# A change to a kernel

A Trainium2 kernel in Tile. Each change is traced through the code before it is run; then its result is given, and at the end why.

## The inputs

From the reference program:

~~~python
kernel_name = 'mk_conv_seq_d1_conv_nchw384_a830e4'
def setup_inputs(seed: int = 0):
    np.random.seed(seed)
    _w = jnp.asarray
    def _rec_inputs():
        import jax
        import jax.numpy as jnp
        _gk = jax.random.key(seed)
        x = -0.0005058 + 1 * jax.random.normal(jax.random.fold_in(_gk, 1), (4, 384, 48, 48), jnp.float32)
        return x
    x = _rec_inputs()
    def _L0_conv_setup():
        import jax, jax.numpy as jnp
        import numpy as np
        from jax import lax
        DIM = 384
        NUM_HEADS = 8
        HEAD_DIM = DIM // NUM_HEADS
        KS = 7
        LN_EPS = 1e-06
        BN_EPS = 1e-05
        def _layernorm(t, g, b):
            mu = jnp.mean(t, axis=-1, keepdims=True)
            var = jnp.mean(jnp.square(t - mu), axis=-1, keepdims=True)
            return (t - mu) * lax.rsqrt(var + LN_EPS) * g + b
        key = jax.random.key(seed)
        ks = jax.random.split(key, 8)
        B, C, H, W = (4, DIM, 48, 48)
        x = jax.random.normal(ks[0], (B, C, H, W), dtype=jnp.float32)
        conv_w = jax.random.normal(ks[1], (C, 1, KS, KS), dtype=jnp.float32) * (1.0 / KS)
        bn_gamma = jnp.ones((C,), jnp.float32)
        bn_beta = jnp.zeros((C,), jnp.float32)
        bn_mean = jnp.zeros((C,), jnp.float32)
        bn_var = jnp.ones((C,), jnp.float32)
        ln_gamma = jnp.ones((C,), jnp.float32)
        ln_beta = jnp.zeros((C,), jnp.float32)
        qkv_w = jax.random.normal(ks[2], (3 * C, C), dtype=jnp.float32) * C ** (-0.5)
        qkv_b = jnp.zeros((3 * C,), jnp.float32)
        proj_w = jax.random.normal(ks[3], (C, C), dtype=jnp.float32) * C ** (-0.5)
        proj_b = jnp.zeros((C,), jnp.float32)
        return dict(x=x, conv_w=conv_w, bn_gamma=bn_gamma, bn_beta=bn_beta, bn_mean=bn_mean, bn_var=bn_var, ln_gamma=ln_gamma, ln_beta=ln_beta, qkv_w=qkv_w, qkv_b=qkv_b, proj_w=proj_w, proj_b=proj_b)
    _L0_conv_all = _L0_conv_setup()
    _L0_conv_in = {k: v for k, v in _L0_conv_all.items() if k in ('conv_w', 'bn_gamma', 'bn_beta', 'bn_mean', 'bn_var', 'ln_gamma', 'ln_beta', 'qkv_w', 'qkv_b', 'proj_w', 'proj_b', )}
    del _L0_conv_all
    return {
        "x": x,
        "L0_conv_conv_w": _L0_conv_in["conv_w"],
        "L0_conv_bn_gamma": _L0_conv_in["bn_gamma"],
        "L0_conv_bn_beta": _L0_conv_in["bn_beta"],
        "L0_conv_bn_mean": _L0_conv_in["bn_mean"],
        "L0_conv_bn_var": _L0_conv_in["bn_var"],
        "L0_conv_ln_gamma": _L0_conv_in["ln_gamma"],
        "L0_conv_ln_beta": _L0_conv_in["ln_beta"],
        "L0_conv_qkv_w": _L0_conv_in["qkv_w"],
        "L0_conv_qkv_b": _L0_conv_in["qkv_b"],
        "L0_conv_proj_w": _L0_conv_in["proj_w"],
        "L0_conv_proj_b": _L0_conv_in["proj_b"],
    }
~~~

## The kernel

This version passes the check below. Parts that the changes do not touch are left out, as marked.

~~~python
from collections import deque
from contextlib import ExitStack
import concourse.bass as bass
import concourse.tile as tile
from concourse import mybir
from concourse.masks import make_identity
from concourse._compat import with_exitstack
F32 = mybir.dt.float32
AF = mybir.ActivationFunctionType
ALU = mybir.AluOpType
AX = mybir.AxisListType
P = 128
NH = 8
HD = 48
KS = 7
LN_EPS = 1e-6
BN_EPS = 1e-5
SAFE = 1e15
RG = 8
BATCH = 6
NSLOT = 12
X_SLOT, OUT_SLOT, LN_SLOT = 3, 5, 9
def segments(a: bass.AP):
    heads = a[0:288].rearrange("(c h d) f -> h d c f", c=3, h=2)
    tails = a[288:384].rearrange("(h c r) f -> h r c f", h=2, c=3)
    return [(0, heads[0]), (48, tails[0]), (64, heads[1]), (112, tails[1])]
@with_exitstack
def unshifted_pass(
    ctx: ExitStack,
    tc: tile.TileContext,
    x: bass.AP,
# ... lines 32 to 35 left out
    qk_b: bass.AP,
    v_b: bass.AP,
    qkv_wT: bass.AP,
    proj_wT: bass.AP,
    proj_b: bass.AP,
    out: bass.AP,
    inside: bass.AP,
):
    nc = tc.nc
    B, C, N = x.shape
    W = 48
    H = N // W
    CC = C // P
    G = RG * W
    NG = N // G
    NB = G // P
    NP = NH // 2
    KB = N // P
    SCALE = float(HD) ** -0.5
    HA = HD + 1
    NT = B * NG
    PAD = KS // 2
    const = ctx.enter_context(tc.tile_pool(name="const", bufs=1))
    big = ctx.enter_context(tc.tile_pool(name="big", bufs=1))
    work = ctx.enter_context(tc.tile_pool(name="work", bufs=2))
    dram = ctx.enter_context(tc.tile_pool(name="dram", bufs=2, space=bass.MemoryType.DRAM))
    ps_r = ctx.enter_context(tc.tile_pool(name="ps_r", bufs=3, space=bass.MemoryType.PSUM))
    ps_o = ctx.enter_context(tc.tile_pool(name="ps_o", bufs=1, space=bass.MemoryType.PSUM))
    ps_m = ctx.enter_context(tc.tile_pool(name="ps_m", bufs=1, space=bass.MemoryType.PSUM))
    def ring():
        return ps_r.tile([P, 2, 512], F32, tag="r", name="r")
    def bank():
        return ps_m.tile([P, 512], F32, tag="m", name="m")
    def over_chunks(a):
        return a.rearrange("p (o g) -> p o g", o=1).to_broadcast([P, CC, G])
    def load_packed(dst, src):
        for p0, piece in segments(src):
            nc.sync.dma_start(out=dst[p0 : p0 + piece.shape[0]], in_=piece)
    xn = {}
    def load_x(b, g):
        t = big.tile([P, CC, G], F32, tag=f"xn{g}", name=f"xn{b}_{g}")
        load_packed(t, x[b, :, g * G : (g + 1) * G])
        xn[b, g] = t
    slabs = {}
    def load_slab(b, g):
        first, end = max(0, g * RG - PAD), min(H, (g + 1) * RG + PAD)
        t = work.tile([P, CC, (RG + 2 * PAD) * W], F32, tag="slab", name=f"slab{b}_{g}")
        load_packed(t[:, :, 0 : (end - first) * W], x[b, :, first * W : end * W])
        slabs[b, g] = (t, first, end)
    nc.scalar.preload_act_table_set("natural_log_exp_and_others")
    load_slab(0, 0)
    T0 = KS * KS
    table = dram.tile([C, T0 + 4], F32, tag="table", name="table", bufs=1)
    table2 = dram.tile([C, 4], F32, tag="table2", name="table2", bufs=1)
    by_part = table.rearrange("(c p) t -> p c t", p=P)
    by_part2 = table2.rearrange("(c p) t -> p c t", p=P)
    by_head2 = table2.rearrange("(h j d) t -> j d h t", j=2, d=HD)
    with nc.allow_non_contiguous_dma(reason="a few vectors, once"):
        nc.scalar.dma_start(out=by_part[:, :, 0:T0], in_=conv_w)
        for i in range(4):
            nc.scalar.dma_start(out=by_part[:, :, T0 + i], in_=bn[:, i])
        for i in range(2):
            nc.gpsimd.dma_start(out=by_part2[:, :, i], in_=ln[:, i])
            for j in range(2):
                nc.gpsimd.dma_start(out=by_head2[j, :, :, 2 + i], in_=qk_b[j, :, i])
    vec = const.tile([P, CC, T0 + 4], F32, tag="vec", name="vec")
    vec2 = const.tile([P, CC, 4], F32, tag="vec2", name="vec2")
    load_packed(vec, table)
    load_packed(vec2, table2)
    for g in range(NG):
        load_x(0, g)
    w_qk = const.tile([P, CC, 2, CC, P], F32, tag="w_qk", name="w_qk")
    w_v = const.tile([P, CC, C], F32, tag="w_v", name="w_v")
    w_o = const.tile([P, CC, C], F32, tag="w_o", name="w_o")
    staged = []
    for c in range(CC):
        st = work.tile([P, 2, C], F32, tag="pt", name="pt", bufs=9)
        for p0, piece in segments(qkv_wT[:, 0 : 2 * C]):
            nc.scalar.dma_start(
                out=st[p0 : p0 + piece.shape[0]].rearrange("p i f -> p (i f)"), in_=piece[:, c, :]
            )
        staged.append(st)
    for dst, src in ((w_v, qkv_wT[:, 2 * C :]), (w_o, proj_wT)):
        for p0, piece in segments(src):
            nc.scalar.dma_start(out=dst[p0 : p0 + piece.shape[0]], in_=piece)
    vb = const.tile([P, C], F32, tag="vb", name="vb")
    pb = const.tile([P, CC], F32, tag="pb", name="pb")
    nc.scalar.dma_start(out=vb, in_=v_b.to_broadcast([P, C]))
    nc.scalar.dma_start(out=pb, in_=proj_b)
    neg_half = const.tile([P, CC], F32, tag="neg_half", name="neg_half")
    nc.gpsimd.memset(neg_half, -0.5)
    mean_w = const.tile([P, P], F32, tag="mean_w", name="mean_w")
    nc.gpsimd.memset(mean_w, 1.0 / C)
    eps = const.tile([P, 1], F32, tag="eps", name="eps")
    nc.gpsimd.memset(eps, LN_EPS)
    inv = const.tile([P, CC], F32, tag="inv", name="inv")
    shift = const.tile([P, CC], F32, tag="shift", name="shift")
    cw = const.tile([P, CC, T0], F32, tag="cw", name="cw")
    gain, beta = vec2[:, :, 0], vec2[:, :, 1]
    nc.gpsimd.tensor_scalar_add(inv, vec[:, :, T0 + 3], BN_EPS)
    nc.gpsimd.tensor_tensor(inv, inv, neg_half, ALU.pow)
    nc.vector.tensor_mul(inv, inv, vec[:, :, T0])
    nc.vector.tensor_mul(shift, vec[:, :, T0 + 2], inv)
    nc.vector.tensor_sub(shift, vec[:, :, T0 + 1], shift)
    for c in range(CC):
        nc.vector.tensor_scalar(cw[:, c, :], vec[:, c, 0:T0], inv[:, c : c + 1], None, ALU.mult)
    taps = sorted(range(KS * KS), key=lambda t: t != KS * KS // 2)
    accs = {}
    def conv_ops(t):
        b, g = divmod(t, NG)
        if t + 1 < NT:
            load_slab(*divmod(t + 1, NG))
        slab, first, end = slabs.pop((b, g))
        acc = work.tile([P, CC, G], F32, tag="acc", name=f"acc{t}")
        accs[t] = acc
        for c in range(CC):
            img = slab[:, c, : (end - first) * W].rearrange("p (h w) -> p h w", w=W)
            a = acc[:, c, :].rearrange("p (h w) -> p h w", w=W)
            for tap in taps:
                dy, dx = tap // KS - PAD, tap % KS - PAD
                r0, r1 = max(g * RG, -dy), min((g + 1) * RG, H - dy)
                c0, c1 = max(0, -dx), min(W, W - dx)
                if r0 >= r1:
                    continue
                src = img[:, r0 + dy - first : r1 + dy - first, c0 + dx : c1 + dx]
                dst = a[:, r0 - g * RG : r1 - g * RG, c0:c1]
                weight = cw[:, c, tap : tap + 1]
                if tap == taps[0]:
                    nc.vector.tensor_scalar(
                        dst, src, weight, shift[:, c : c + 1], ALU.mult, ALU.add
                    )
                else:
                    nc.vector.scalar_tensor_tensor(dst, src, weight, dst, ALU.mult, ALU.add)
                yield
    points = []
    for t in range(NT):
        if t % NG == 0 and t:
            points += [("kv", t, g) for g in range(NG)]
        points += [("slot", t, s) for s in range(NSLOT)]
    share = {pt: [] for pt in points}
    at = 0
    for t in range(1, NT):
        due = points.index(("slot", t - 1, LN_SLOT))
        n = CC * KS * KS
        for i in range(n):
            share[points[at + i * (due - at) // n]].append(t)
        at = due
    streams = {}
    def convolve(point, half):
        mine = share[point]
        cut = (len(mine) + 1) // 2
        for t in mine[:cut] if half == 0 else mine[cut:]:
            if t not in streams:
                streams[t] = conv_ops(t)
            next(streams[t], None)
    def chunk_sum(src):
        s = work.tile([P, G], F32, tag="sum", name="sum")
        nc.vector.tensor_add(s, src[:, 0, :], src[:, 1, :])
        nc.vector.tensor_add(s, s, src[:, 2, :])
        return s
    def spread_mean(s):
        m = bank()
        nc.tensor.matmul(m[:, :G], lhsT=mean_w, rhs=s, start=True, stop=True)
        return m
    def centre(src, m):
        nc.vector.tensor_sub(src, src, over_chunks(m[:, :G]))
        sq = work.tile([P, CC, G], F32, tag="sq", name="sq", bufs=1)
        nc.scalar.activation(sq, src, AF.Square)
        return sq
    def inverse_root(m):
        y = work.tile([P, G], F32, tag="y", name="y", bufs=1)
        u = work.tile([P, G], F32, tag="u", name="u", bufs=1)
        nc.scalar.activation(u, m[:, :G], AF.Ln, bias=eps)
        nc.scalar.activation(y, u, AF.Exp, scale=-0.5)
        nc.scalar.activation(u, y, AF.Square)
        return y, u
    def newton(m, y, u):
        nc.vector.scalar_tensor_tensor(u, m[:, :G], eps, u, ALU.add, ALU.mult)
        nc.vector.scalar_tensor_tensor(u, u, -1.0, y, ALU.add, ALU.mult)
        nc.vector.scalar_tensor_tensor(y, u, -0.5, y, ALU.mult, ALU.add)
        return y
    def project(dst, weights, src, n=G):
        for c in range(CC):
            nc.tensor.matmul(dst, lhsT=weights(c), rhs=src(c), start=c == 0, stop=c == CC - 1)
    def gather_tails(dst, src):
        for c in range(CC):
            for r in (0, 64):
                nc.sync.dma_start(
                    out=dst[r + 16 * c : r + 16 * c + 16], in_=src[r + HD : r + 64, c, :]
                )
    keys, values = {}, {}
    def keys_values(b, g):
        src = xn[b, g]
        k = big.tile([P, CC, G], F32, tag=f"k{g}", name=f"k{b}_{g}")
        k3 = big.tile([P, G], F32, tag=f"kt{g}", name=f"kt{b}_{g}")
        v = big.tile([P, NB, NH, HA], F32, tag=f"v{g}", name=f"v{b}_{g}")
        nc.gpsimd.memset(v[:, :, :, HD:HA], 1.0)
        for u0 in range(0, CC + NB, 2):
            r = ring()
            for j in range(2):
                u = u0 + j
                if u < CC:
                    project(r[:, j, :G], lambda c: w_qk[:, c, 1, u, :], lambda c: src[:, c, :])
                else:
                    blk = u - CC
                    project(
                        r[:, j, :C],
                        lambda c: src[:, c, blk * P : (blk + 1) * P],
                        lambda c: w_v[:, c, :],
                    )
            for j in range(2):
                u = u0 + j
                if u < CC:
                    nc.scalar.activation(
                        k[:, u, :], r[:, j, :G], AF.Identity, bias=qkb[:, 1, u : u + 1]
                    )
                else:
                    nc.vector.tensor_add(
                        v[:, u - CC, :, 0:HD],
                        r[:, j, :C].rearrange("p (h d) -> p h d", d=HD),
                        vb.rearrange("p (h d) -> p h d", d=HD),
                    )
        gather_tails(k3, k)
        keys[b, g], values[b, g] = (k, k3), v
    qkb = const.tile([P, 2, CC], F32, tag="qkb", name="qkb")
    for c in range(CC):
        st = staged[c]
        heads = st[:, :, 0:288].rearrange("p i (c h d) -> p i c h d", h=2, d=HD)
        tails = st[:, :, 288:384].rearrange("p i (h c r) -> p i h c r", h=2, r=16)
        for h in range(2):
            nc.scalar.copy(w_qk[:, c, :, :, 64 * h : 64 * h + HD], heads[:, :, :, h, :])
            nc.scalar.copy(w_qk[:, c, :, :, 64 * h + HD : 64 * h + 64], tails[:, :, h, :, :])
    for i in range(2):
        m = bank()
        for u in range(CC):
            project(m[:, u : u + 1], lambda c: w_qk[:, c, i, u, :], lambda c: beta[:, c : c + 1])
        nc.vector.tensor_add(qkb[:, i, :], m[:, 0:CC], vec2[:, :, 2 + i])
    nc.vector.tensor_add(qkb[:, 0, :], qkb[:, 0, :], beta)
    m = bank()
    project(m[:, :C], lambda c: beta[:, c : c + 1].to_broadcast([P, P]), lambda c: w_v[:, c, :])
    nc.vector.tensor_add(vb, vb, m[:, :C])
    for c in range(CC):
        nc.scalar.mul(w_qk[:, c], w_qk[:, c], gain[:, c : c + 1])
        nc.scalar.mul(w_v[:, c], w_v[:, c], gain[:, c : c + 1])
    queries = {}
    def query_step(t, u):
        b, g = divmod(t, NG)
        if u == 0:
            q = work.tile([P, CC, G], F32, tag="q", name=f"q{t}")
            q3 = work.tile([P, G], F32, tag="qt", name=f"qt{t}")
            queries[t] = q, q3
        q = queries[t][0]
        m = bank()
        project(m[:, :G], lambda c: w_qk[:, c, 0, u, :], lambda c: xn[b, g][:, c, :])
        nc.scalar.activation(q[:, u, :], m[:, :G], AF.Identity, bias=qkb[:, 0, u : u + 1])
    def query_end(t, rs):
        acc = accs.pop(t)
        q, q3 = queries[t]
        nc.vector.tensor_mul(acc, acc, over_chunks(rs))
        for c in range(CC):
            nc.vector.scalar_tensor_tensor(
                q[:, c, :], acc[:, c, :], gain[:, c : c + 1], q[:, c, :], ALU.mult, ALU.add
            )
        gather_tails(q3, q)
    sums = ps_o.tile([P, 512], F32, tag="o", name="o")
    outputs = {}
    def pair_end(t, p):
        if p == 0:
            ao = work.tile([P, CC, G], F32, tag="ao", name=f"ao{t}")
            ao3 = work.tile([P, G], F32, tag="aot", name=f"aot{t}", bufs=1)
            den = dram.tile([NH, G], F32, tag="den", name=f"den{t}")
            outputs[t] = ao, ao3, den
        ao, ao3, den = outputs[t]
        dst = ao[:, p, :] if p < CC else ao3
        for j in range(2):
            r = 64 * j
            nc.scalar.copy(dst[r : r + HA], sums[r : r + HA, :G])
            nc.sync.dma_start(out=den[2 * p + j : 2 * p + j + 1], in_=dst[r + HD : r + HA])
        if p == NP - 1:
            for c in range(CC):
                for r in (0, 64):
                    nc.sync.dma_start(
                        out=ao[r + HD : r + 64, c, :], in_=ao3[r + 16 * c : r + 16 * c + 16]
                    )
    def divide(t):
        ao, ao3, den = outputs[t]
        few = NH * G // P
        rd = work.tile([P, few], F32, tag="rd", name="rd")
        rden = dram.tile([NH, G], F32, tag="rden", name=f"rden{t}")
        rb = work.tile([P, CC, G], F32, tag="rb", name="rb", bufs=1)
        flat = "h (k f) -> (h k) f"
        nc.sync.dma_start(out=rd, in_=den.rearrange(flat, f=few))
        nc.vector.reciprocal(rd, rd)
        nc.sync.dma_start(out=rden.rearrange(flat, f=few), in_=rd)
        for bound, op in ((SAFE, ALU.is_le), (1 / SAFE, ALU.is_ge)):
            nc.vector.scalar_tensor_tensor(inside, rd, bound, inside, op, ALU.mult)
        heads = rden[0:6].rearrange("(c h) n -> h c n", h=2)
        for j in range(2):
            r = 64 * j
            nc.sync.dma_start(
                out=rb[r : r + HD], in_=heads[j : j + 1].to_broadcast([HD, CC, G])
            )
            last = rden[6 + j : 7 + j].rearrange("o (x n) -> o x n", x=1)
            nc.sync.dma_start(out=rb[r + HD : r + 64], in_=last.to_broadcast([16, CC, G]))
        return rb
    residuals = {}
    def load_residual(t):
        b, g = divmod(t, NG)
        xr = work.tile([P, CC, G], F32, tag="xr", name=f"xr{t}", bufs=1)
        nc.sync.dma_start(
            out=xr, in_=x[b, :, g * G : (g + 1) * G].rearrange("(c p) n -> p c n", p=P)
        )
        residuals[t] = xr
    def output_step(t, co):
        b, g = divmod(t, NG)
        ao, xr = outputs[t][0], residuals[t]
        m = bank()
        project(m[:, :G], lambda c: w_o[:, c, co * P : (co + 1) * P], lambda c: ao[:, c, :])
        nc.vector.scalar_tensor_tensor(
            xr[:, co, :], m[:, :G], pb[:, co : co + 1], xr[:, co, :], ALU.add, ALU.add
        )
        nc.sync.dma_start(
            out=out[b, co * P : (co + 1) * P, g * G : (g + 1) * G], in_=xr[:, co, :]
        )
    weighing = []
    def scores(t, s):
        b = t // NG
        p, k0 = s // (KB // BATCH), s % (KB // BATCH) * BATCH
        q, q3 = queries[t]
        batch = []
        for kb in range(k0, k0 + BATCH):
            k, k3 = keys[b, kb // NB]
            blk = kb % NB
            r = ring()
            for j in range(2):
                rows = slice(64 * j, 64 * j + HD)
                kk, qq = (k[rows, p, :], q[rows, p, :]) if p < CC else (k3[rows], q3[rows])
                nc.tensor.matmul(
                    r[:, j, :G], lhsT=kk[:, blk * P : (blk + 1) * P], rhs=qq, start=True, stop=True
                )
            pt = work.tile([P, 2, G], F32, tag="pt", name="pt", bufs=9)
            nc.scalar.activation(pt, r[:, :, :G], AF.Exp, scale=SCALE)
            batch.append((kb, pt))
        weighing.append((t, p, batch))
    def weigh():
        t, p, batch = weighing.pop(0)
        for kb, pt in batch:
            for j in range(2):
                r = 64 * j
                nc.tensor.matmul(
                    sums[r : r + HA, :G],
                    lhsT=values[t // NG, kb // NB][:, kb % NB, 2 * p + j, :],
                    rhs=pt[:, j, :],
                    start=kb == 0,
                    stop=kb == KB - 1,
                )
        if batch[-1][0] == KB - 1:
            pair_end(t, p)
    first = conv_ops(0)
    for g in range(NG):
        src = xn[0, g]
        for _ in range(12):
            next(first, None)
        m = spread_mean(chunk_sum(src))
        sq = centre(src, m)
        for _ in range(12):
            next(first, None)
        m = spread_mean(chunk_sum(sq))
        rs = newton(m, *inverse_root(m))
        nc.vector.tensor_mul(src, src, over_chunks(rs))
        keys_values(0, g)
        if g == 0:
            for u in range(CC):
                query_step(0, u)
    for _ in first:
        pass
    m = spread_mean(chunk_sum(accs[0]))
    sq = centre(accs[0], m)
    m = spread_mean(chunk_sum(sq))
    query_end(0, newton(m, *inverse_root(m)))
    for t in range(NT):
        b, g = divmod(t, NG)
        if g == 0 and b:
            weigh()
            for gk in range(NG):
                convolve(("kv", t, gk), 0)
                keys_values(b, gk)
                convolve(("kv", t, gk), 1)
        following = t + 1 < NT
        coming = b + 1 < B
        held = {}
        for s in range(NSLOT):
            point = ("slot", t, s)
            scores(t, s)
            convolve(point, 0)
            if s == 0:
                if t:
                    load_residual(t - 1)
                if coming:
                    load_x(b + 1, g)
            if s < CC and following:
                query_step(t + 1, s)
            if s == X_SLOT and coming:
                held["m"] = spread_mean(held.pop("s"))
                held["sq"] = centre(xn[b + 1, g], held.pop("m"))
            if s == X_SLOT + 1 and coming:
                m = spread_mean(held.pop("s"))
                held["root"] = m, *inverse_root(m)
            if s in range(OUT_SLOT, OUT_SLOT + CC) and t:
                output_step(t - 1, s - OUT_SLOT)
            if s == LN_SLOT and following:
                held["m"] = spread_mean(held.pop("s"))
                held["sq"] = centre(accs[t + 1], held.pop("m"))
            if s == LN_SLOT + 1 and following:
                m = spread_mean(held.pop("s"))
                held["root"] = m, *inverse_root(m)
            if weighing[0][0] != t or s:
                weigh()
            convolve(point, 1)
            if s == 0 and t:
                held["rb"] = divide(t - 1)
            if s == X_SLOT - 1 and coming:
                held["s"] = chunk_sum(xn[b + 1, g])
            if s in (X_SLOT, LN_SLOT) and "sq" in held:
                held["s"] = chunk_sum(held.pop("sq"))
            if s == X_SLOT + 1 and coming:
                rs = newton(*held.pop("root"))
                nc.vector.tensor_mul(xn[b + 1, g], xn[b + 1, g], over_chunks(rs))
            if s == OUT_SLOT - 1 and t:
                ao = outputs[t - 1][0]
                nc.vector.tensor_mul(ao, ao, held.pop("rb"))
            if s == LN_SLOT - 1 and following:
                held["s"] = chunk_sum(accs[t + 1])
            if s == LN_SLOT + 1 and following:
                query_end(t + 1, newton(*held.pop("root")))
    weigh()
    load_residual(NT - 1)
    rb = divide(NT - 1)
    ao = outputs[NT - 1][0]
    nc.vector.tensor_mul(ao, ao, rb)
    for co in range(CC):
        output_step(NT - 1, co)
def conv_attention(tc: tile.TileContext, *args):
    nc = tc.nc
    few = NH * RG * 48 // P
    with tc.tile_pool(name="keep", bufs=1) as keep:
        inside = keep.tile([P, few], F32, tag="inside", name="inside")
        outside = keep.tile([P, few], F32, tag="outside", name="outside")
        ones = keep.tile([P, 1], F32, tag="ones_col", name="ones_col")
        total = keep.tile([1, 1], F32, tag="total", name="total")
        flag = keep.tile([1, 1], mybir.dt.int32, tag="flag", name="flag")
        nc.vector.memset(inside, 1.0)
        nc.vector.memset(ones, 1.0)
        unshifted_pass(tc, *args, inside)
        nc.vector.tensor_scalar(outside, inside, 0.5, None, ALU.is_lt)
        with tc.tile_pool(name="ps_f", bufs=1, space=bass.MemoryType.PSUM) as ps_f:
            count = ps_f.tile([1, few], F32, tag="count", name="count")
            nc.tensor.matmul(count, lhsT=ones, rhs=outside, start=True, stop=True)
            nc.vector.tensor_reduce(total, count, AX.X, ALU.add)
        nc.vector.tensor_copy(flag, total)
        n_outside = nc.values_load(flag[0:1, 0:1])
        with tc.If(n_outside > 0):
            shifted_pass(tc, *args)
@with_exitstack
def shifted_pass(
    ctx: ExitStack,
    tc: tile.TileContext,
    x: bass.AP,
# ... lines 504 to 513 left out
):
    nc = tc.nc
    B, C, N = x.shape
    W = 48
    H = N // W
    CC = C // P
    G = RG * W
    NG = N // G
    NB = G // P
    NP = NH // 2
    KB = N // P
    SCALE = float(HD) ** -0.5
    HA = HD + 1
    KP = 64 + HA
    const = ctx.enter_context(tc.tile_pool(name="const", bufs=1))
    work = ctx.enter_context(tc.tile_pool(name="work", bufs=2))
    kv = ctx.enter_context(tc.tile_pool(name="kv", bufs=NG + 1))
    ps_s = ctx.enter_context(tc.tile_pool(name="ps_s", bufs=2, space=bass.MemoryType.PSUM))
    ps_o = ctx.enter_context(tc.tile_pool(name="ps_o", bufs=1, space=bass.MemoryType.PSUM))
    ps_m = ctx.enter_context(tc.tile_pool(name="ps_m", bufs=3, space=bass.MemoryType.PSUM))
    def psum():
        return ps_m.tile([P, 512], F32, tag="m", name="pm")
    x_tiles = {}
    def load_x(b):
        t = const.tile([P, CC, N], F32, tag="x", name=f"x{b}")
        for c in range(CC):
            nc.sync.dma_start(out=t[:, c, :], in_=x[b, c * P : (c + 1) * P, :])
        x_tiles[b] = t
    load_x(0)
    ident = const.tile([P, P], F32, tag="ident", name="ident")
    make_identity(nc, ident)
    neg_half = const.tile([P, NB], F32, tag="neg_half", name="neg_half")
    nc.gpsimd.memset(neg_half, -0.5)
    def load(name, src, shape):
        t = const.tile(shape, F32, tag=name, name=name)
        nc.scalar.dma_start(out=t, in_=src)
        return t
    cw = load("cw", conv_w, [P, CC, KS * KS])
    bn_sb = load("bn_sb", bn, [P, 4, CC])
    ln_sb = load("ln_sb", ln, [P, 2, CC])
    pb = load("pb", proj_b, [P, CC])
    vb = load("vb", v_b.to_broadcast([P, C]), [P, C])
    ln_p = const.tile([P, 2, NP], F32, tag="ln_p", name="ln_p")
    qkb = const.tile([P, 2, NP], F32, tag="qkb", name="qkb")
    nc.gpsimd.memset(ln_p, 0.0)
    nc.gpsimd.memset(qkb, 0.0)
    ones = const.tile([1, NP], F32, tag="ones", name="ones")
# ... lines 561 to 567 left out
    w_qk = const.tile([P, CC, 2, NH, 64], F32, tag="w_qk", name="w_qk")
    w_v = const.tile([P, CC, C], F32, tag="w_v", name="w_v")
    w_o = const.tile([P, CC, C], F32, tag="w_o", name="w_o")
# ... lines 571 to 580 left out
    inv = const.tile([P, CC], F32, tag="inv", name="inv")
    shift = const.tile([P, CC], F32, tag="shift", name="shift")
# ... lines 583 to 589 left out
    def normalized(src, dst):
        xt = work.tile([P, NB, C], F32, tag="xt", name="xt")
        st = work.tile([P, NB, nc.vector.BN_STATS_DIM], F32, tag="st", name="st")
        mv = work.tile([P, NB, nc.vector.BN_AGGR_DIM], F32, tag="mv", name="mv")
        rs = work.tile([P, NB], F32, tag="rs", name="rs")
# ... lines 595 to 618 left out
    def x_normalized(b, g):
        xs = x_tiles[b]
        kept = {}
        def dst(xt, blk):
            kept["xn"] = xt
            return xt[:, blk, :].rearrange("p (h d) -> p h d", d=HD)
# ... lines 625 to 627 left out
        xnT = work.tile([P, CC, G], F32, tag="xnT", name="xnT")
# ... lines 629 to 642 left out
        return xnT
    def pair_projection(xnT, which, p, dst):
        ps = psum()
        for c in range(CC):
            nc.tensor.matmul(
                ps[:, :G],
                lhsT=w_qk[:, c, which, 2 * p : 2 * p + 2, :].rearrange("p h d -> p (h d)"),
                rhs=xnT[:, c, :],
                start=c == 0,
                stop=c == CC - 1,
            )
        nc.scalar.activation(dst, ps[:, :G], AF.Identity, bias=qkb[:, which, p : p + 1])
    keys, values = {}, {}
    def kv_part(b, g):
        xnT = yield from x_normalized(b, g)
        k = kv.tile([P, NP, G], F32, tag="k", name=f"k{b}_{g}")
        v = kv.tile([P, NB, NH, HA], F32, tag="v", name=f"v{b}_{g}")
# ... lines 660 to 679 left out
        keys[b, g], values[b, g] = k, v
    taps = sorted(range(KS * KS), key=lambda t: t != KS * KS // 2)
    queries, residuals = {}, {}
    def q_part(b, g):
        xs = x_tiles[b]
        xr = work.tile([P, CC, G], F32, tag="xr", name=f"xr{b}_{g}")
        nc.gpsimd.tensor_copy(xr, xs[:, :, g * G : (g + 1) * G])
        residuals[b, g] = xr
        acc = work.tile([P, CC, G], F32, tag="acc", name="acc", bufs=1)
# ... lines 689 to 708 left out
        lt = work.tile([P, NB, NH, 64], F32, tag="lt", name="lt", bufs=1)
# ... lines 710 to 716 left out
        for p in range(NP):
            q = work.tile([P, G], F32, tag="q", name=f"q{b}_{g}_{p}", bufs=2 * NP)
# ... lines 719 to 733 left out
    def max_part(b, g, p):
        q = queries[b, g][p]
        part = work.tile([P, 2 * NB, NG], F32, tag="part", name="part")
# ... lines 737 to 751 left out
        neg = work.tile([P, 2 * NB], F32, tag="neg", name="neg")
# ... lines 753 to 755 left out
        negT = work.tile([2 * NB, P], F32, tag="negT", name="negT")
# ... lines 757 to 765 left out
    def pair_output(b, g, p, osb):
        if p == 0:
            outputs[b, g] = work.tile([P, NB, NH, HD], F32, tag="ao", name="ao", bufs=1)
        ao = outputs[b, g]
# ... lines 770 to 777 left out
        rden = work.tile([P, NB, 2, 1], F32, tag="rden", name="rden")
# ... lines 779 to 785 left out
    def group_output(b, g):
        ao = outputs.pop((b, g))
        xr = residuals.pop((b, g))
        aoT = work.tile([P, CC, G], F32, tag="aoT", name="aoT", bufs=1)
# ... lines 790 to 799 left out
        for co in range(CC):
# ... lines 801 to 817 left out
    def advance(n):
        for _ in range(n):
            while behind:
                try:
                    next(behind[0])
                    break
                except StopIteration:
                    behind.popleft()
            else:
                return
    def finish():
        while behind:
            advance(1)
    def attention(b, g, p, ahead, units):
        q = queries[b, g][p]
        o = ps_o.tile([P, 512], F32, tag="o", name="o")
        osb = work.tile([P, G], F32, tag="osb", name="osb")
        nc.gpsimd.memset(osb[32:64, :], 0.0)
        def weigh(kb, pt):
            for j in range(2):
                r = 64 * j
                nc.tensor.matmul(
                    o[r : r + HA, :G],
                    lhsT=values[b, kb // NB][:, kb % NB, 2 * p + j, :],
                    rhs=pt[:, j, :],
                    start=kb == 0,
                    stop=kb == KB - 1,
                )
        last = None
        for kb in range(KB):
            s = ps_s.tile([P, 2, 512], F32, tag="s", name="s")
# ... lines 849 to 858 left out
            pt = work.tile([P, 2, G], F32, tag="pt", name="pt", bufs=3)
# ... lines 860 to 880 left out
        for _ in max_part(b, 0, 0):
# ... lines 882 to 904 left out
def kernel(**inputs):
# ... lines 906 to 909 left out
    B, C, H, W = x.shape
    def given(name):
        return np.asarray(inputs["L0_conv_" + name])
    def by_channel(*names):
        return np.stack([given(n) for n in names]).reshape(len(names), -1, P).transpose(2, 0, 1)
    def by_pair(v):
        return v.reshape(-1, NH // 2, 2, HD).transpose(2, 3, 0, 1)
# ... lines 917 to 932 left out
    for name, a in laid.items():
        a = np.ascontiguousarray(a)
        arrays[f"in_{name}_dram"] = a
        args.append(
            nc.dram_tensor(
# ... lines 938 to 940 left out
    args.append(nc.dram_tensor("out_0_dram", (B, C, H * W), F32, kind="ExternalOutput").ap())
# ... lines 942 to 946 left out
~~~

## The check

Each version is built for the chip and then run in the instruction-level simulator with its race detector on. The run must end, and the outputs must be finite and agree with the reference within bounds. A version can fail by a data race, a semaphore race, a deadlock, NaN or inf, wrong values, a read of memory that it has not written, or a refusal by the build. The simulator fills memory that was never written with NaN and refuses most reads of bytes that still belong to an earlier tile. Tile gives a tile its slot at its first write; tiles of one tag take their slots in the order in which the code first writes them, while other ready work may be reordered; a deadlock over slots is found when the kernel is built.

## Change 1, to the kernel above

~~~diff
--- before.py
+++ after.py
@@ -1,5 +1,6 @@
 from collections import deque
 from contextlib import ExitStack
+from itertools import chain
 import concourse.bass as bass
 import concourse.tile as tile
 from concourse import mybir
@@ -19,7 +20,8 @@
 RG = 8
 BATCH = 6
 NSLOT = 12
-X_SLOT, OUT_SLOT, LN_SLOT = 3, 5, 9
+X_SLOTS = 4, 7
+OUT_SLOTS = 5, 8, 10
 def segments(a: bass.AP):
     heads = a[0:288].rearrange("(c h d) f -> h d c f", c=3, h=2)
     tails = a[288:384].rearrange("(h c r) f -> h r c f", h=2, c=3)
@@ -62,15 +64,17 @@
     ps_r = ctx.enter_context(tc.tile_pool(name="ps_r", bufs=3, space=bass.MemoryType.PSUM))
     ps_o = ctx.enter_context(tc.tile_pool(name="ps_o", bufs=1, space=bass.MemoryType.PSUM))
     ps_m = ctx.enter_context(tc.tile_pool(name="ps_m", bufs=1, space=bass.MemoryType.PSUM))
+    engines = {mybir.EngineType.PE, mybir.EngineType.DVE, mybir.EngineType.Activation}
+    ctx.enter_context(tc.manual_schedule(engines=engines))
     def ring():
         return ps_r.tile([P, 2, 512], F32, tag="r", name="r")
     def bank():
         return ps_m.tile([P, 512], F32, tag="m", name="m")
     def over_chunks(a):
         return a.rearrange("p (o g) -> p o g", o=1).to_broadcast([P, CC, G])
-    def load_packed(dst, src):
+    def load_packed(dst, src, queue=nc.sync):
         for p0, piece in segments(src):
-            nc.sync.dma_start(out=dst[p0 : p0 + piece.shape[0]], in_=piece)
+            queue.dma_start(out=dst[p0 : p0 + piece.shape[0]], in_=piece)
     xn = {}
     def load_x(b, g):
         t = big.tile([P, CC, G], F32, tag=f"xn{g}", name=f"xn{b}_{g}")
@@ -84,6 +88,8 @@
         slabs[b, g] = (t, first, end)
     nc.scalar.preload_act_table_set("natural_log_exp_and_others")
     load_slab(0, 0)
+    for g in range(NG):
+        load_x(0, g)
     T0 = KS * KS
     table = dram.tile([C, T0 + 4], F32, tag="table", name="table", bufs=1)
     table2 = dram.tile([C, 4], F32, tag="table2", name="table2", bufs=1)
@@ -100,10 +106,8 @@
                 nc.gpsimd.dma_start(out=by_head2[j, :, :, 2 + i], in_=qk_b[j, :, i])
     vec = const.tile([P, CC, T0 + 4], F32, tag="vec", name="vec")
     vec2 = const.tile([P, CC, 4], F32, tag="vec2", name="vec2")
-    load_packed(vec, table)
-    load_packed(vec2, table2)
-    for g in range(NG):
-        load_x(0, g)
+    load_packed(vec, table, nc.scalar)
+    load_packed(vec2, table2, nc.scalar)
     w_qk = const.tile([P, CC, 2, CC, P], F32, tag="w_qk", name="w_qk")
     w_v = const.tile([P, CC, C], F32, tag="w_v", name="w_v")
     w_o = const.tile([P, CC, C], F32, tag="w_o", name="w_o")
@@ -111,17 +115,17 @@
     for c in range(CC):
         st = work.tile([P, 2, C], F32, tag="pt", name="pt", bufs=9)
         for p0, piece in segments(qkv_wT[:, 0 : 2 * C]):
-            nc.scalar.dma_start(
+            nc.gpsimd.dma_start(
                 out=st[p0 : p0 + piece.shape[0]].rearrange("p i f -> p (i f)"), in_=piece[:, c, :]
             )
         staged.append(st)
-    for dst, src in ((w_v, qkv_wT[:, 2 * C :]), (w_o, proj_wT)):
-        for p0, piece in segments(src):
-            nc.scalar.dma_start(out=dst[p0 : p0 + piece.shape[0]], in_=piece)
+    load_packed(w_v, qkv_wT[:, 2 * C :], nc.gpsimd)
+    load_packed(w_o, proj_wT, nc.gpsimd)
     vb = const.tile([P, C], F32, tag="vb", name="vb")
+    vbp = const.tile([P, CC, 1], F32, tag="vbp", name="vbp")
     pb = const.tile([P, CC], F32, tag="pb", name="pb")
-    nc.scalar.dma_start(out=vb, in_=v_b.to_broadcast([P, C]))
-    nc.scalar.dma_start(out=pb, in_=proj_b)
+    nc.gpsimd.dma_start(out=vb, in_=v_b.to_broadcast([P, C]))
+    nc.gpsimd.dma_start(out=pb, in_=proj_b)
     neg_half = const.tile([P, CC], F32, tag="neg_half", name="neg_half")
     nc.gpsimd.memset(neg_half, -0.5)
     mean_w = const.tile([P, P], F32, tag="mean_w", name="mean_w")
@@ -132,13 +136,14 @@
     shift = const.tile([P, CC], F32, tag="shift", name="shift")
     cw = const.tile([P, CC, T0], F32, tag="cw", name="cw")
     gain, beta = vec2[:, :, 0], vec2[:, :, 1]
-    nc.gpsimd.tensor_scalar_add(inv, vec[:, :, T0 + 3], BN_EPS)
-    nc.gpsimd.tensor_tensor(inv, inv, neg_half, ALU.pow)
-    nc.vector.tensor_mul(inv, inv, vec[:, :, T0])
-    nc.vector.tensor_mul(shift, vec[:, :, T0 + 2], inv)
-    nc.vector.tensor_sub(shift, vec[:, :, T0 + 1], shift)
-    for c in range(CC):
-        nc.vector.tensor_scalar(cw[:, c, :], vec[:, c, 0:T0], inv[:, c : c + 1], None, ALU.mult)
+    def taps_weights():
+        nc.gpsimd.tensor_scalar_add(inv, vec[:, :, T0 + 3], BN_EPS)
+        nc.gpsimd.tensor_tensor(inv, inv, neg_half, ALU.pow)
+        nc.vector.tensor_mul(inv, inv, vec[:, :, T0])
+        nc.vector.tensor_mul(shift, vec[:, :, T0 + 2], inv)
+        nc.vector.tensor_sub(shift, vec[:, :, T0 + 1], shift)
+        for c in range(CC):
+            nc.vector.tensor_scalar(cw[:, c, :], vec[:, c, 0:T0], inv[:, c : c + 1], None, ALU.mult)
     taps = sorted(range(KS * KS), key=lambda t: t != KS * KS // 2)
     accs = {}
     def conv_ops(t):
@@ -167,24 +172,46 @@
                 else:
                     nc.vector.scalar_tensor_tensor(dst, src, weight, dst, ALU.mult, ALU.add)
                 yield
-    points = []
+    def spare(t, s, half):
+        b, g = divmod(t, NG)
+        other = 0.0
+        if b + 1 < B:
+            other += {(3, 1): 1.0, (4, 1): 1.4, (5, 1): 1.0, (8, 0): 3.0}.get((s, half), 0.0)
+        if t:
+            other += {(2, 0): 0.7, (4, 1): 1.4}.get((s, half), 0.0)
+            other += 0.6 if half and s in OUT_SLOTS else 0.0
+        if t + 1 < NT:
+            first, second = norm_slots(t)
+            other += {
+                (first - 1, 1): 1.0,
+                (first, 1): 1.4,
+                (first + 1, 1): 1.0,
+                (second + 1, 0): 4.7,
+            }.get((s, half), 0.0)
+        return max(0.0, 4.0 - other)
+    def norm_slots(t):
+        return (6, 9) if t else (8, 10)
+    points, room = [], []
     for t in range(NT):
         if t % NG == 0 and t:
-            points += [("kv", t, g) for g in range(NG)]
-        points += [("slot", t, s) for s in range(NSLOT)]
+            points += [("kv", t, g, h) for g in range(NG) for h in range(2)]
+            room += [4.0] * (2 * NG)
+        points += [("slot", t, s, h) for s in range(NSLOT) for h in range(2)]
+        room += [spare(t, s, h) for s in range(NSLOT) for h in range(2)]
     share = {pt: [] for pt in points}
     at = 0
     for t in range(1, NT):
-        due = points.index(("slot", t - 1, LN_SLOT))
-        n = CC * KS * KS
-        for i in range(n):
-            share[points[at + i * (due - at) // n]].append(t)
+        due = points.index(("slot", t - 1, norm_slots(t - 1)[0], 0))
+        total, n, done, sofar = sum(room[at:due]), CC * KS * KS, 0, 0.0
+        for i in range(at, due):
+            sofar += room[i]
+            upto = round(n * sofar / total)
+            share[points[i]] += [t] * (upto - done)
+            done = upto
         at = due
     streams = {}
-    def convolve(point, half):
-        mine = share[point]
-        cut = (len(mine) + 1) // 2
-        for t in mine[:cut] if half == 0 else mine[cut:]:
+    def convolve(*point):
+        for t in share[point]:
             if t not in streams:
                 streams[t] = conv_ops(t)
             next(streams[t], None)
@@ -199,6 +226,7 @@
         return m
     def centre(src, m):
         nc.vector.tensor_sub(src, src, over_chunks(m[:, :G]))
+    def squares(src):
         sq = work.tile([P, CC, G], F32, tag="sq", name="sq", bufs=1)
         nc.scalar.activation(sq, src, AF.Square)
         return sq
@@ -208,7 +236,7 @@
         nc.scalar.activation(u, m[:, :G], AF.Ln, bias=eps)
         nc.scalar.activation(y, u, AF.Exp, scale=-0.5)
         nc.scalar.activation(u, y, AF.Square)
-        return y, u
+        return m, y, u
     def newton(m, y, u):
         nc.vector.scalar_tensor_tensor(u, m[:, :G], eps, u, ALU.add, ALU.mult)
         nc.vector.scalar_tensor_tensor(u, u, -1.0, y, ALU.add, ALU.mult)
@@ -229,6 +257,7 @@
         k = big.tile([P, CC, G], F32, tag=f"k{g}", name=f"k{b}_{g}")
         k3 = big.tile([P, G], F32, tag=f"kt{g}", name=f"kt{b}_{g}")
         v = big.tile([P, NB, NH, HA], F32, tag=f"v{g}", name=f"v{b}_{g}")
+        keys[b, g], values[b, g] = (k, k3), v
         nc.gpsimd.memset(v[:, :, :, HD:HA], 1.0)
         for u0 in range(0, CC + NB, 2):
             r = ring()
@@ -250,33 +279,53 @@
                         k[:, u, :], r[:, j, :G], AF.Identity, bias=qkb[:, 1, u : u + 1]
                     )
                 else:
-                    nc.vector.tensor_add(
-                        v[:, u - CC, :, 0:HD],
-                        r[:, j, :C].rearrange("p (h d) -> p h d", d=HD),
-                        vb.rearrange("p (h d) -> p h d", d=HD),
+                    nc.scalar.copy(
+                        v[:, u - CC, :, 0:HD], r[:, j, :C].rearrange("p (h d) -> p h d", d=HD)
                     )
-        gather_tails(k3, k)
-        keys[b, g], values[b, g] = (k, k3), v
+            if u0 == 2:
+                gather_tails(k3, k)
+            yield
     qkb = const.tile([P, 2, CC], F32, tag="qkb", name="qkb")
-    for c in range(CC):
-        st = staged[c]
-        heads = st[:, :, 0:288].rearrange("p i (c h d) -> p i c h d", h=2, d=HD)
-        tails = st[:, :, 288:384].rearrange("p i (h c r) -> p i h c r", h=2, r=16)
-        for h in range(2):
-            nc.scalar.copy(w_qk[:, c, :, :, 64 * h : 64 * h + HD], heads[:, :, :, h, :])
-            nc.scalar.copy(w_qk[:, c, :, :, 64 * h + HD : 64 * h + 64], tails[:, :, h, :, :])
-    for i in range(2):
+    def weights_layout():
+        for c in range(CC):
+            st = staged[c]
+            heads = st[:, :, 0:288].rearrange("p i (c h d) -> p i c h d", h=2, d=HD)
+            tails = st[:, :, 288:384].rearrange("p i (h c r) -> p i h c r", h=2, r=16)
+            for h in range(2):
+                nc.scalar.copy(w_qk[:, c, :, :, 64 * h : 64 * h + HD], heads[:, :, :, h, :])
+                nc.scalar.copy(w_qk[:, c, :, :, 64 * h + HD : 64 * h + 64], tails[:, :, h, :, :])
+        r = ring()
+        for i in range(2):
+            for u in range(CC):
+                project(
+                    r[:, 0, 8 * i + u : 8 * i + u + 1],
+                    lambda c: w_qk[:, c, i, u, :],
+                    lambda c: beta[:, c : c + 1],
+                )
+        project(
+            r[:, 1, :C], lambda c: beta[:, c : c + 1].to_broadcast([P, P]), lambda c: w_v[:, c, :]
+        )
+        for c in range(CC):
+            nc.scalar.mul(w_qk[:, c], w_qk[:, c], gain[:, c : c + 1])
+        for c in range(CC):
+            nc.scalar.mul(w_v[:, c], w_v[:, c], gain[:, c : c + 1])
+        for i in range(2):
+            nc.vector.tensor_add(qkb[:, i, :], r[:, 0, 8 * i : 8 * i + CC], vec2[:, :, 2 + i])
+        nc.vector.tensor_add(qkb[:, 0, :], qkb[:, 0, :], beta)
+        nc.vector.tensor_add(vb, vb, r[:, 1, :C])
+        row = dram.tile([1, C], F32, tag="row", name="row", bufs=1)
+        nc.sync.dma_start(out=row, in_=vb[0:1, :])
+        with nc.allow_non_contiguous_dma(reason="one vector, once"):
+            load_packed(vbp, row.rearrange("o c -> c o"))
+    def output_bias():
         m = bank()
-        for u in range(CC):
-            project(m[:, u : u + 1], lambda c: w_qk[:, c, i, u, :], lambda c: beta[:, c : c + 1])
-        nc.vector.tensor_add(qkb[:, i, :], m[:, 0:CC], vec2[:, :, 2 + i])
-    nc.vector.tensor_add(qkb[:, 0, :], qkb[:, 0, :], beta)
-    m = bank()
-    project(m[:, :C], lambda c: beta[:, c : c + 1].to_broadcast([P, P]), lambda c: w_v[:, c, :])
-    nc.vector.tensor_add(vb, vb, m[:, :C])
-    for c in range(CC):
-        nc.scalar.mul(w_qk[:, c], w_qk[:, c], gain[:, c : c + 1])
-        nc.scalar.mul(w_v[:, c], w_v[:, c], gain[:, c : c + 1])
+        for co in range(CC):
+            project(
+                m[:, co : co + 1],
+                lambda c: w_o[:, c, co * P : (co + 1) * P],
+                lambda c: vbp[:, c, :],
+            )
+        nc.vector.tensor_add(pb, pb, m[:, 0:CC])
     queries = {}
     def query_step(t, u):
         b, g = divmod(t, NG)
@@ -391,83 +440,101 @@
                 )
         if batch[-1][0] == KB - 1:
             pair_end(t, p)
-    first = conv_ops(0)
-    for g in range(NG):
-        src = xn[0, g]
-        for _ in range(12):
-            next(first, None)
-        m = spread_mean(chunk_sum(src))
-        sq = centre(src, m)
-        for _ in range(12):
-            next(first, None)
-        m = spread_mean(chunk_sum(sq))
-        rs = newton(m, *inverse_root(m))
-        nc.vector.tensor_mul(src, src, over_chunks(rs))
-        keys_values(0, g)
-        if g == 0:
+    streams[1] = conv_ops(1)
+    early = chain(conv_ops(0), streams[1])
+    def convolve_first(n):
+        for _ in range(n):
+            next(early, None)
+    making = iter(())
+    for g in range(NG + 1):
+        src = xn[0, g] if g < NG else accs[0]
+        if g == NG:
             for u in range(CC):
                 query_step(0, u)
-    for _ in first:
-        pass
-    m = spread_mean(chunk_sum(accs[0]))
-    sq = centre(accs[0], m)
-    m = spread_mean(chunk_sum(sq))
-    query_end(0, newton(m, *inverse_root(m)))
+        m = spread_mean(chunk_sum(src))
+        next(making, None)
+        centre(src, m)
+        sq = squares(src)
+        if g == 0:
+            taps_weights()
+        convolve_first(8)
+        m = spread_mean(chunk_sum(sq))
+        next(making, None)
+        root = inverse_root(m)
+        convolve_first(8)
+        rs = newton(*root)
+        if g == NG:
+            query_end(0, rs)
+            next(making)
+            break
+        nc.vector.tensor_mul(src, src, over_chunks(rs))
+        convolve_first(14)
+        next(making, None)
+        if g == 0:
+            weights_layout()
+        making = keys_values(0, g)
+    output_bias()
     for t in range(NT):
         b, g = divmod(t, NG)
         if g == 0 and b:
             weigh()
             for gk in range(NG):
-                convolve(("kv", t, gk), 0)
-                keys_values(b, gk)
-                convolve(("kv", t, gk), 1)
+                making = keys_values(b, gk)
+                next(making)
+                convolve("kv", t, gk, 0)
+                next(making)
+                convolve("kv", t, gk, 1)
+                next(making)
         following = t + 1 < NT
-        coming = b + 1 < B
-        held = {}
+        coming = None
+        total = {}
+        first, second = norm_slots(t)
         for s in range(NSLOT):
-            point = ("slot", t, s)
             scores(t, s)
-            convolve(point, 0)
+            if s == 2 and t:
+                rb = divide(t - 1)
+            if s == X_SLOTS[1] + 1 and coming is not None:
+                rs = newton(*root)
+                nc.vector.tensor_mul(coming, coming, over_chunks(rs))
+            if s == second + 1 and following:
+                query_end(t + 1, newton(*root))
+            if s == X_SLOTS[0] + 1 and coming is not None:
+                sq = squares(coming)
+            if s == first + 1 and following:
+                sq = squares(accs[t + 1])
+            convolve("slot", t, s, 0)
             if s == 0:
                 if t:
                     load_residual(t - 1)
-                if coming:
+                if b + 1 < B:
                     load_x(b + 1, g)
+                    coming = xn[b + 1, g]
             if s < CC and following:
                 query_step(t + 1, s)
-            if s == X_SLOT and coming:
-                held["m"] = spread_mean(held.pop("s"))
-                held["sq"] = centre(xn[b + 1, g], held.pop("m"))
-            if s == X_SLOT + 1 and coming:
-                m = spread_mean(held.pop("s"))
-                held["root"] = m, *inverse_root(m)
-            if s in range(OUT_SLOT, OUT_SLOT + CC) and t:
-                output_step(t - 1, s - OUT_SLOT)
-            if s == LN_SLOT and following:
-                held["m"] = spread_mean(held.pop("s"))
-                held["sq"] = centre(accs[t + 1], held.pop("m"))
-            if s == LN_SLOT + 1 and following:
-                m = spread_mean(held.pop("s"))
-                held["root"] = m, *inverse_root(m)
+            if s in total:
+                m = spread_mean(total.pop(s))
+            elif s in OUT_SLOTS and t:
+                output_step(t - 1, OUT_SLOTS.index(s))
             if weighing[0][0] != t or s:
                 weigh()
-            convolve(point, 1)
-            if s == 0 and t:
-                held["rb"] = divide(t - 1)
-            if s == X_SLOT - 1 and coming:
-                held["s"] = chunk_sum(xn[b + 1, g])
-            if s in (X_SLOT, LN_SLOT) and "sq" in held:
-                held["s"] = chunk_sum(held.pop("sq"))
-            if s == X_SLOT + 1 and coming:
-                rs = newton(*held.pop("root"))
-                nc.vector.tensor_mul(xn[b + 1, g], xn[b + 1, g], over_chunks(rs))
-            if s == OUT_SLOT - 1 and t:
+            if s == X_SLOTS[0] and coming is not None:
+                centre(coming, m)
+            if s == first and following:
+                centre(accs[t + 1], m)
+            if (s == X_SLOTS[1] and coming is not None) or (s == second and following):
+                root = inverse_root(m)
+            convolve("slot", t, s, 1)
+            if s == OUT_SLOTS[0] - 1 and t:
                 ao = outputs[t - 1][0]
-                nc.vector.tensor_mul(ao, ao, held.pop("rb"))
-            if s == LN_SLOT - 1 and following:
-                held["s"] = chunk_sum(accs[t + 1])
-            if s == LN_SLOT + 1 and following:
-                query_end(t + 1, newton(*held.pop("root")))
+                nc.vector.tensor_mul(ao, ao, rb)
+            if s == X_SLOTS[0] - 1 and coming is not None:
+                total[X_SLOTS[0]] = chunk_sum(coming)
+            if s == first - 1 and following:
+                total[first] = chunk_sum(accs[t + 1])
+            if s == X_SLOTS[0] + 1 and coming is not None:
+                total[X_SLOTS[1]] = chunk_sum(sq)
+            if s == first + 1 and following:
+                total[second] = chunk_sum(sq)
     weigh()
     load_residual(NT - 1)
     rb = divide(NT - 1)
~~~

### Trace

1. Hunks, in order.
- Import `chain`; `X_SLOTS = 4, 7`, `OUT_SLOTS = 5, 8, 10`.
- `manual_schedule` for PE, DVE and ACT; `load_packed` takes a queue.
- `xn` loads move earlier; `vec`, `vec2` go to the ACT queue; `pt` staging, `w_v`, `w_o`, `vb`, `pb` go to GpSimd; new tile `vbp`.
- `inv`, `shift`, `cw` move into `taps_weights`.
- `share` is rebuilt from `spare` and `norm_slots`.
- `squares` is split from `centre`; `inverse_root` returns `m`.
- `keys_values` becomes a generator; `v` is copied by ACT without `vb`.
- `weights_layout` (tag `r`, DRAM `row`, `vbp`) and `output_bias` (tag `m`, `pb`).
- New prologue; new slot loop over tags `m`, `sum`, `sq`, `y`, `u`, `rb`.

The trace takes the strictest reading of `manual_schedule`, code order on those three engines. The partly omitted functions belong to `shifted_pass` and the host side, which the diff does not touch.

2. SBUF bytes per partition, padded to 32.
- const: 640+64+9216+4608+4608+1536+512+608, plus six small tiles of 32, plus `vbp` 32 = 22016.
- big: 27648+27648+9216+28224 = 92736.
- work: slab 16128, pt 27648, acc 9216, sum 3072, sq 4608, y and u 3072, q 9216, qt 3072, ao 9216, aot 1536, rd 128, rb 4608, xr 4608 = 96128.
- keep: 224.

Total 211104 against about 208 KiB, leaving about 1,700 bytes. PSUM stays at 6+1+1 = 8 banks.

3. Moved DMAs. All are fp32 to fp32 plain copies without transpose or PSUM, which GpSimd may issue. `vec2` is read on the ACT queue from the pool tile `table2`, written on GpSimd earlier in the code, a tracked tile dependency. The 4-byte runs into `vbp` stand inside `allow_non_contiguous_dma`.

4. Prologue convolution. Is `cw` written first? `chain` is lazy, and `taps_weights()` at g = 0 precedes the first `convolve_first(8)`. For t = 0 even dy = -3 gives r0 = 3 < r1 = 8, so there are 3×49 = 147 yields. Trips g = 0..5 spend 30 each: 147 is reached in g = 4, before `chunk_sum(accs[0])` at g = 6. Stream 1 gets 180−147+16 = 49 early; `share` offers 147 more, and `next(streams[t], None)` absorbs the surplus.

5. `share`. `due` is ("slot", t−1, first, 0), exclusive, so the last point is (first−1, 1). In the loop `convolve("slot", t, s, 1)` stands above `total[first] = chunk_sum(accs[t + 1])`. At the last i, `sofar` equals `total`, so `upto` = 147. Stream t+2 starts at slot `first` of t, when `acc` t was already released by `query_end` in t−1: two live tiles in two slots. `load_slab` of t+1 is traced after stream t−1 is spent.

6. `keys_values`. u0 = 0, 2, 4 gives three yields. Each prologue trip has three `next(making, None)`; g = 6 has two plus `next(making)`; the later batches have three. `gather_tails(k3, k)` at u0 = 2 follows the writes of k[:, 0], k[:, 1], k[:, 2]. `v` blocks 0, 1, 2 come from u = 3, 4, 5, and the memset covers column 48. `weights_layout()` precedes the first trip, so `qkb` and the scaled weights exist. ACT reading PSUM into SBUF is legal.

7. `weights_layout`. Six one-column groups share bank r[:, 0] at columns 0..2 and 8..10. Does a later `start` spoil an earlier one? The Trainium skill, PSUM — Partial Sum Buffer, states that the first matmul clears bits, not data, and only groups open together collide. Each `project` closes its three matmuls before the next begins. DVE reads just 0:3 and 8:11, and r[:, 1, :384], all written. The `gain` multiplies follow the matmuls that read the unscaled weights.

8. Value bias. Normalised weights sum to one, so `vb` may be added after the division: W_o·vb joins `pb`. `vbp` is filled through `segments`, partitions 0–47, 48–63, 64–111, 112–127, the same order as the rows of `w_o`. `output_bias()` precedes every `output_step`, and its `bank()` follows the last `newton`.

9. The single `m` slot, t = 0 (first 8, second 10). s = 0..2: queries. s = 4: mean, `centre`. s = 7: variance, `root`. s = 8: `newton(*root)` is traced at the top, before `spread_mean(total.pop(8))`, then `centre`. s = 10: variance; s = 11: `query_end`. Every reader precedes the next `bank()`.

10. Middle trip (first 6, second 9).
- s = 4: mean, `centre(coming)`, `ao *= rb` from s = 2.
- s = 5: `sq`, output 0, then total[6] and total[7], filling both `sum` slots.
- s = 6: pops 6, `centre(acc)`.
- s = 7: new `sq` (the old one was summed at s = 5), pops 7, `root`, total[9].
- s = 8: `newton`, then output 1.
- s = 9: `root`. s = 10: `query_end`, then output 2.

No key of `total` equals 5, 8 or 10 when t > 0, so the `elif` drops no output. For b = 3 `coming` stays None; at t = 23 only outputs remain. `divide(t - 1)` at s = 2 follows `pair_end(t−1, 3)`, traced at s = 0 or at the batch head.

11. `pt` slots under fixed order. `scores` wants 6 tiles while the previous 6 await `weigh`: 12 against `bufs=9`. Is that a cycle? Exps 0–2 take the 3 free slots and release the 3 ring slots; score matmuls 3–5 then fill those. All six score pairs are done, with exps 3–5 waiting. PE must reach `weigh` without any ACT work traced behind those exps. Between them PE has at most one `bank()` user; at s = 0 with t > 0 the previous reader is DVE work of the trip before, and in the other slots:
- s = 1, 2: the previous reader is the query activation of the slot before.
- s = 5, 7: `squares` sits behind the exps, but output 0 needs only `ao` and `centre` of s = 4, and `spread_mean` needs a sum from s = 5 and `centre` of s = 6.
- s = 8, 10 (11 for t = 0 has no bank user): `newton` needs the ACT root of the previous slot.
- s = 4, 6, 9: sums from earlier slots, through DVE work that depends on nothing later.

So `weigh` runs and frees six slots. The count 3+3 = 6 is exact, with nothing spare, yet it suffices. `weigh` at a pair start waits for the `pair_end` copies, traced a slot earlier.

12. Batch heads. `weigh()` precedes `keys_values`, releasing old `v`; old `k` has no later reader. `load_x(b + 1, g)` replaces xn[b, g] after its query steps in t−1; xn[b+1, 5] is normalised at s = 8, ahead of `keys_values(b+1, 5)`.

13. Weighing. No fault was followed to a failure. The riskiest place is the fourth `pt` write of a batch under fixed order, closed by `ps_r` with `bufs=3` plus three free `pt` slots. The riskiest new read is `newton(*root)` on a held `m`, closed by its place above `if s in total`. A build-time deadlock from the treatment of `manual_schedule` is the remaining possibility. The forecast is a pass.

Verdict before the run: it passes the check (chance of passing: 82 in 100).

### Result

The version passed the check.

## Why change 1 passed

A near version read memory that it had not written, or went out of bounds:

~~~text
RuntimeError: Attempt to read data for sbuf tensor v0_5_779 (id: 90) accessed memory that's partially uninitialized
~~~

From that version to this one:

~~~diff
--- before.py
+++ after.py
@@ -466,4 +466,5 @@
         if g == NG:
             query_end(0, rs)
+            next(making)
             break
         nc.vector.tensor_mul(src, src, over_chunks(rs))
~~~

The rule comes from the code: `keys_values` is now a generator, so its instructions exist only as far as `next` drives it. `range(0, CC + NB, 2)` gives u0 = 0, 2, 4, so every group needs three calls.

Groups 0 to 4 get three `next(making, None)` in the following prologue trip. Group 5 is driven in the trip g == NG, which breaks before the third one. The `next(making)` after `query_end(0, rs)` supplies it.

Without that line, u0 = 4 is never traced for `keys_values(0, 5)`, so u = 4 and 5 are lost and `v[:, 1:3, :, 0:HD]` stays unwritten. All of `k` and `gather_tails` are done by u0 = 2, which is why the message names `v0_5_779` and no key tile. `values[b, g]` is now registered at the top of the generator, so the build finds the tile.

The message does not name the reader. It is likely the matmul in `weigh` at kb = 16, whose `lhsT` spans 49 columns, with only column 48 set by the memset: "partially uninitialized". In the earlier kernel `keys_values` was a plain function that always ran to its end. The pass comes from the simulator; a chip run is not run.

The trace in hindsight. Step 6 decided it: "g = 6 has two plus `next(making)`" is the line that the near version lacks. Step 13 did not rank it among the riskiest places.

Step 2 miscounts. With `few` = 24, `rd` is 96 bytes in two slots: "rd 128" should be 192, and work is 96192, not 96128. "keep: 224" should be 96+96+32+32+32 = 288. The total is 211232, leaving about 1,600 bytes, not 211104 and about 1,700; it still fits.

Steps 9 and 11 rested on an assumed meaning of `manual_schedule`. The pass settles the doubt about a build-time deadlock and shows that the tiles fit.

To carry over. When a function that emits instructions becomes a generator, count its yields against the `next` calls for every instance, above all the last one before a `break`. A missing call drops the final writes with no error at build time if the tile was registered and already partly written before them.
